# A change to a kernel

A Trainium2 kernel in raw Bass. Each change is traced through the code before it is run; then its result is given, and at the end why.

## The inputs

From the reference program:

~~~python
kernel_name = 'mk_sandwich_d1_jaxref_r4_e4b3e1'
~~~

The reference program's inputs, by name, type and shape:

~~~text
L0_attn_x: float32 [8, 512, 256]
L0_attn_W_qkv: float32 [768, 256]
L0_attn_W_o: float32 [256, 256]
L0_attn_W_LTM: float32 [16, 16, 16]
L0_attn_V_gs: float32 [16]
L0_attn_V_T0: float32 [16]
L0_attn_beta_tau: float32 [16]
L0_attn_beta_gm: float32 [16]
L0_attn_C_ch: float32 [16]
L0_attn_gamma: float32 [16]
L0_attn_alpha_ppd: float32 [1]
L0_attn_IC_threshold: float32 [1]
L0_ffn_W_fc: float32 [1024, 256]
L0_ffn_W_proj: float32 [256, 1024]
~~~

## The kernel

This version passes the check below. Parts that the changes do not touch are left out, as marked.

~~~python
from contextlib import ExitStack
import numpy as np
import concourse.bass as bass
from concourse import mybir
F32 = mybir.dt.float32
F32R = mybir.dt.float32r
BF16 = mybir.dt.bfloat16
ALU = mybir.AluOpType
ACT = mybir.ActivationFunctionType
AX = mybir.AxisListType
B, L, D, H, DK, F = 8, 512, 256, 16, 16, 1024
P = 128
KT = D // P
HALVES = KT
HH = H // HALVES
TILES = L // P
FT = F // P
GRP = 4
SLOTS = 16
HS = SLOTS // HALVES
NS = 4
NZ = 4
NV = 8
NU = 3
LN_EPS = 1e-5
STEPS, BETA, THRESHOLD = 5, 0.9, 1.0
def spike_count(y):
    mem, spikes = np.float32(0), 0
    for _ in range(STEPS):
        reset = np.float32(mem - np.float32(THRESHOLD) > 0)
        mem = np.float32(np.float32(BETA) * mem + y) - reset * np.float32(THRESHOLD)
        spikes += int(mem - np.float32(THRESHOLD) > 0)
    return spikes
def spike_drives():
    out = []
    for k in range(1, STEPS + 1):
        low, high = np.float32(0), np.float32(2)
        while np.nextafter(low, high, dtype=np.float32) < high:
            mid = np.float32((low + high) / 2)
            low, high = (mid, high) if spike_count(mid) < k else (low, mid)
        out.append(float(low))
    return out
DRIVES = spike_drives()
BELOW_ONE = float(np.nextafter(np.float32(1), np.float32(0)))
def step_features(s):
    j = s % HS
    first = j // 2 + 8 * (j % 2)
    return s // HS, (first, first + 4)
def build(nc, x, w_qkv, w_o, w_fc, w_proj, w_ltm, head_params, shared_params, ident, head_mask, pick, out):
    ctx = ExitStack()
    with ctx:
        def sb(name, shape, dt=F32):
            return ctx.enter_context(nc.sbuf_tensor(name, shape, dt))
        def ps(name, shape):
            return ctx.enter_context(nc.psum_tensor(name, shape, F32))
        def sem(name):
            return ctx.enter_context(nc.semaphore(name))
        wqkv_s = sb("wqkv_s", [P, 2, KT, 3 * D], F32R)
        wfc_s = sb("wfc_s", [P, 2, KT, F], F32R)
        wo_sb = sb("wo_sb", [P, HALVES, D])
        wproj_sb = sb("wproj_sb", [P, FT, D])
        ident_sb = sb("ident_sb", [P, P])
        mask_sb = sb("mask_sb", [P, HH])
# ... lines 64 to 82 left out
        nmr = [sb(f"nmr{i}", [P, TILES]) for i in range(4)]
        xa = sb("xa", [P, TILES, D])
        xf = sb("xf", [P, KT, L])
        xt = sb("xt", [P, 2, KT, L], F32R)
# ... lines 87 to 95 left out
        v_rows = nc.dram_tensor("v_rows", (2 * HALVES, P, L), F32, kind="Internal").ap()
        state = sb("state", [P, NS, 2, L])
        prod = sb("prod", [P, NZ, 2, L])
        yt = sb("yt", [P, HALVES, L])
        oo = sb("oo", [P, TILES, D])
        x1 = [sb(f"x1_{i}", [P, TILES, D]) for i in range(2)]
        x1f = sb("x1f", [P, KT, L])
        x1t = sb("x1t", [P, 2, KT, L], F32R)
        hr = sb("hr", [P, 2, L])
        ht = sb("ht", [P, FT, L])
        yf = sb("yf", [P, TILES, D])
        spk = sb("spk", [P, TILES, D])
        sign = sb("sign", [P, 2, STEPS, 2, D], BF16)
        drive_sb = sb("drive_sb", [P, STEPS])
# ... lines 110 to 119 left out
        S = {name: sem(name) for name in """
            x_in params_in tables_in weights_in again_in out_done
            setup_ready setup_exp centred qkv_high qkv_low wide_high wide_low tables_done setup_step
            n1_stats n1_var n1_dev n1_step n1_done  xt_turned xt_done xt_high xt_low
            k_proj k_sq k_var k_dev k_rdev k_spread k_scale k_done k_bank  v_proj v_done  q_proj q_done
            v_out hebb_done state_done prod_done sum_done y_done
            o_proj o_done n2_stats n2_var n2_dev n2_step n2_done x1_done
            n3_stats n3_var n3_dev n3_step n3_done  x1_turned x1t_done x1t_high x1t_low
            up_done relu_done h_done down_done yf_done
            sign_done count_done spk_done n4_stats n4_var n4_dev n4_step n4_done res_done""".split()}
        v_in = [sem(f"v_in{i}") for i in range(NV)]
        def at(value):
            return max(value, 0) if isinstance(value, int) else value
        def run(iteration):
            iteration(0, True, False, False, True)
            iteration(1, True, True, False, True)
            iteration(2, True, True, True, True)
            for g in range(3, B - 1):
                iteration(g, True, True, True, True)
            iteration(B - 1, True, True, True, False)
            iteration(B, False, True, True, False)
            iteration(B + 1, False, False, True, False)
            iteration(B + 2, False, False, False, False)
        def tokens(u):
            return slice(u * P, (u + 1) * P)
        def heads_inside(a):
            return a.rearrange("(h e) n -> e h n", e=DK)
        def heads_first(w):
            return w.rearrange("p (c h e) -> p c h e", h=HH, e=DK)
        def heads_last(w):
            return w.rearrange("p (c e h) -> p c h e", h=HH, e=DK)
        def by_tile(a, b):
            return a[b * L:(b + 1) * L, :].rearrange("(u p) d -> p u d", p=P)
        PASSES = ((0, 0), (0, 1), (1, 0))
        block = ctx.enter_context(nc.Block())
        @block.sync
        def _(sp):
            sp.dma_start(xa[:, :, :], by_tile(x, 0)).then_inc(S["x_in"], 16)
            sp.dma_start(ident_sb[:, :], ident).then_inc(S["tables_in"], 16)
            sp.dma_start(wqkv_raw, w_qkv.rearrange("(t p) n -> p t n", p=P)).then_inc(S["tables_in"], 16)
            sp.dma_start(mask_sb[:, :], heads_inside(head_mask)).then_inc(S["tables_in"], 16)
            sp.dma_start(wt[:, :], heads_inside(w_ltm)).then_inc(S["params_in"], 16)
            sp.dma_start(hp[:, :, :].rearrange("p n t -> p (n t)"),
                         heads_inside(head_params.rearrange("p n t -> p (n t)"))).then_inc(S["params_in"], 16)
            sp.dma_start(shp[:, :], shared_params).then_inc(S["params_in"], 16)
            sp.dma_start(wo_sb[:, :, :], w_o.rearrange("(t p) n -> p t n", p=P)).then_inc(S["weights_in"], 16)
            sp.dma_start(wfc_raw, w_fc.rearrange("(t p) n -> p t n", p=P)).then_inc(S["weights_in"], 16)
            sp.dma_start(wproj_sb[:, :, :], w_proj.rearrange("(t p) n -> p t n", p=P)).then_inc(S["weights_in"], 16)
            def load_x(b):
                sp.wait_ge(S["xt_turned"], at(KT * b))
                sp.dma_start(xa[:, :, :], by_tile(x, b)).then_inc(S["x_in"], 16)
            def store_v(b, half):
                sp.wait_ge(S["v_done"], at(2 * b + half + 1))
                sp.dma_start(v_rows[(2 * b + half) % 4], vf[:, half, :]).then_inc(S["v_out"], 16)
            def spread_v(b, s):
                half, features = step_features(s)
                if s % HS == 0:
                    sp.wait_ge(S["v_out"], 16 * (2 * b + half + 1))
                for i, d in enumerate(features):
                    n = 2 * (SLOTS * b + s) + i
                    sp.wait_ge(S["hebb_done"], at(n - NV + 1))
                    rows = v_rows[(2 * b + half) % 4, d * HH:(d + 1) * HH, :]
                    sp.dma_start(vrep[:, n % NV, :], rows.unsqueeze(0).broadcast_to([DK, HH, L])).then_inc(
                        v_in[n % NV], 16)
            def store_out(b):
                sp.wait_ge(S["res_done"], at(b + 1))
                sp.dma_start(by_tile(out, b), x1[b % 2][:, :, :]).then_inc(S["out_done"], 16)
            def load_again(b):
                sp.wait_ge(S["out_done"], at(16 * (b - 1)))
                sp.dma_start(x1[b % 2][:, :, :], by_tile(x, b)).then_inc(S["again_in"], 16)
            load_x(1)
            store_v(0, 0)
            for g in range(B):
                for s in range(SLOTS):
                    spread_v(g, s)
                    if s == 4: store_v(g, 1)
                    if s == 6 and g >= 3: store_out(g - 3)
                    if s == 8 and g >= 1: load_again(g - 1)
                    if s == 13 and g < B - 1: store_v(g + 1, 0)
                    if s == 12 and g < B - 2: load_x(g + 2)
            store_out(B - 3)
            load_again(B - 1)
            store_out(B - 2)
            store_out(B - 1)
            sp.wait_ge(S["out_done"], at(16 * B))
        @block.tensor
        def _(pe):
            def turn_x(b, t):
                pe.wait_ge(S["k_done"], at(2 * b))
                pe.wait_ge(S["xt_done"], at(KT * b + t))
                pe.wait_ge(S["n1_done"], at(TILES * (b + 1)))
                for u in range(TILES):
                    last = pe.transpose(p_a[:, tokens(u)], xa[:, u, t * P:(t + 1) * P], ident_sb[:, :])
                last.then_inc(S["xt_turned"], 1)
            def project(b, first_col, done):
                for t in range(KT):
                    for i, j in PASSES:
                        last = pe.matmul(p_a[:, :], wqkv_s[:, i, t, first_col:first_col + P], xt[:, j, t, :],
                                         start=(t == i == j == 0), stop=(t == KT - 1 and i == 1))
                last.then_inc(S[done], 1)
            def project_v(b, half):
                pe.wait_ge(S["xt_low"], at(KT * (b + 1)))
                pe.wait_ge(S["k_done"], at(2 * b + half))
                project(b, 2 * D + half * P, "v_proj")
            def project_k(b, half):
                pe.wait_ge(S["v_done"], at(2 * b + half + 1))
                project(b, D + half * P, "k_proj")
            def project_q(b, half):
                pe.wait_ge(S["k_dev"], at(2 * b + half + 1))
                project(b, half * P, "q_proj")
            def key_variance(b, half):
                pe.wait_ge(S["k_sq"], at(2 * b + half + 1))
                for u in range(TILES):
                    last = pe.matmul(p_a[:, u * HH:(u + 1) * HH], ksq[:, u * P:(u + 1) * P], mean_sb[:, :],
                                     start=True, stop=True)
                last.then_inc(S["k_var"], 1)
            def key_scale(b, half):
                pe.wait_ge(S["k_spread"], at(2 * b + half + 1))
                pe.wait_ge(S["q_done"], at(2 * b + half + 1))
                for u in range(TILES):
                    scale = krx[:, u, :, :].rearrange("p e h -> p (e h)")
                    last = pe.transpose(p_a[:, tokens(u)], scale, ident_sb[:, :])
                last.then_inc(S["k_scale"], 1)
            def sums(b, m):
                half, dl = m // 4, m % 4
                if dl == 0:
                    pe.wait_ge(S["y_done"], at(2 * b + half))
                    pe.wait_ge(S["q_done"], at(2 * b + half + 1))
                    pe.matmul(p_y[:, :], wblk[:, half, :, :].rearrange("p d h -> p (d h)"), qf[:, half, :],
                              start=True, stop=False, skip_group_check=True)
                pe.wait_ge(S["prod_done"], at(SLOTS * b + 2 * m + 2))
                for grp in range(GRP):
                    s = 2 * m + grp // 2
                    last = pe.matmul(p_y[32 * grp:32 * grp + 32, :], summer[:, half, dl, grp, :],
                                     prod[:, s % NZ, grp % 2, :], start=False, stop=(dl == 3),
                                     skip_group_check=True)
                last.then_inc(S["sum_done"], 1)
            def project_out(b, t):
                pe.wait_ge(S["relu_done"], at(FT * b - 1 + t))
                pe.wait_ge(S["y_done"], at(2 * (b + 1)))
                for i in range(2):
                    for half in range(HALVES):
                        last = pe.matmul(p_c[(t + 1) % 2][:, i * D:(i + 1) * D], yt[:, half, tokens(2 * t + i)],
                                         wo_sb[:, half, :], start=(half == 0), stop=(half == HALVES - 1))
                last.then_inc(S["o_proj"], 1)
            def down(b, u, part, next_too):
                if part == 0:
                    if u < 2:
                        if u == 0: pe.wait_ge(S["h_done"], at(FT * (b + 1)))
                        if next_too: pe.wait_ge(S["o_done"], at(2 * (b + 1) + u + 1))
                    else:
                        pe.wait_ge(S["yf_done"], at(TILES * b + u - 1))
                for f in range(part * FT // 2, (part + 1) * FT // 2):
                    last = pe.matmul(p_c[(u + 1) % 2][:, 0:D], ht[:, f, tokens(u)], wproj_sb[:, f, :],
                                     start=(f == 0), stop=(f == FT - 1))
                if part == 1:
                    last.then_inc(S["down_done"], 1)
            def count_spikes(b, pair, next_too):
                pe.wait_ge(S["sign_done"], at(2 * b + pair + 1))
                if next_too: pe.wait_ge(S["x1t_done"], at(KT * (b + 1) + pair + 1))
                for j in range(STEPS):
                    last = pe.matmul(p_c[(pair + 1) % 2][:, :], ident_b[:, :], sign[:, pair, j, :, :],
                                     start=(j == 0), stop=(j == STEPS - 1))
                last.then_inc(S["count_done"], 1)
            def turn_x1(b, t):
                pe.wait_ge(S["n3_done"], at(TILES * (b + 1)))
                pe.wait_ge(S["o_done"], at(2 * (b + 1)))
                pe.wait_ge(S["yf_done"], at(TILES * (b - 1) + 3 + t))
                for u in range(TILES):
                    last = pe.transpose(p_c[(t + 1) % 2][:, tokens(u)], oo[:, u, t * P:(t + 1) * P], ident_sb[:, :])
                last.then_inc(S["x1_turned"], 1)
            def up(b, f):
                pe.wait_ge(S["x1t_low"], at(KT * (b + 1)))
                pe.wait_ge(S["relu_done"], at(FT * b + f - 1))
                if f < 2: pe.wait_ge(S["spk_done"], at(2 * (b - 1) + f + 1))
                for t in range(KT):
                    for i, j in PASSES:
                        last = pe.matmul(p_c[(f + 1) % 2][:, :], wfc_s[:, i, t, f * P:(f + 1) * P], x1t[:, j, t, :],
                                         start=(t == i == j == 0), stop=(t == KT - 1 and i == 1))
                last.then_inc(S["up_done"], 1)
            pe.wait_ge(S["tables_in"], 48)
            turn_x(0, 0)
            turn_x(0, 1)
            pe.wait_ge(S["qkv_low"], 1)
            project_v(0, 0)
            project_k(0, 0)
            key_variance(0, 0)
            project_q(0, 0)
            key_scale(0, 0)
            pe.wait_ge(S["weights_in"], 48)
            pe.wait_ge(S["tables_done"], 1)
            pe.wait_ge(S["wide_low"], 1)
            def iteration(g, now, before, two_before, after):
                b, b1, b2 = g + 1, g - 1, g - 2
                for s in range(SLOTS):
                    if before and s in (0, 2): sums(b1, 6 + s // 2)
                    if now and s >= 4 and s % 2 == 0: sums(g, (s - 4) // 2)
                    if two_before and s == 1: up(b2, 4)
                    if now:
                        if s == 0: project_v(g, 1)
                        if s == 1: project_k(g, 1)
                        if s == 2: key_variance(g, 1)
                        if s == 3: project_q(g, 1)
                    if two_before:
                        if s == 0: up(b2, 3)
                        if s == 1: up(b2, 5)
                        if s in (2, 3): up(b2, 4 + s)
                    if before and s in (4, 5): project_out(b1, s - 4)
                    if now and s == 5: key_scale(g, 1)
                    if two_before:
                        if s in (5, 6): down(b2, 0, s - 5, before)
                        if s in (6, 7): down(b2, 1, s - 6, before)
                        if 8 <= s < 12: down(b2, s // 2 - 2, s % 2, before)
                    if before and s == 12:
                        turn_x1(b1, 0)
                        turn_x1(b1, 1)
                    if after and s == 13: key_scale(b, 0)
                    if two_before and s == 13:
                        count_spikes(b2, 0, before)
                        count_spikes(b2, 1, before)
                    if after:
                        if s in (6, 7): turn_x(b, s - 6)
                        if s == 9: project_v(b, 0)
                        if s == 10: project_k(b, 0)
                        if s == 11: key_variance(b, 0)
                        if s == 12: project_q(b, 0)
                    if before:
                        if s == 14: up(b1, 0)
                        if s == 15:
                            up(b1, 1)
                            up(b1, 2)
            run(iteration)
        @block.scalar
        def _(act):
            act.wait_ge(S["setup_ready"], 1)
            nc.scalar.activation(zt[:, :], absv[:, :], ACT.Exp, scale=-1.0).then_inc(S["setup_exp"], 1)
            act.wait_ge(S["setup_ready"], 2)
            nc.scalar.activation(ret[:, :], goc[:, :], ACT.Exp, scale=-1.0)
            nc.scalar.activation(signm[:, :], marg[:, :], ACT.Tanh).then_inc(S["setup_exp"], 1)
            def deviation(n, b):
                act.wait_ge(S[f"n{n}_var"], at(b + 1))
                eps = eps_sb[:, 1:2] if n == 4 else eps_sb[:, 0:1]
                nc.scalar.activation(dev[n - 1][:, :], moments[n - 1][:, :, 1], ACT.Sqrt, bias=eps).then_inc(S[f"n{n}_dev"], 1)
            def norm(n, b, src, dst, used, count):
                act.wait_ge(S[f"n{n}_step"], at(2 * (b + 1)))
                act.wait_ge(S[used], at(count))
                for u in range(TILES):
                    nc.scalar.activation(dst[:, u, :], src[:, u, :], ACT.Identity, scale=rdev[n - 1][:, u:u + 1],
                                         bias=nmr[n - 1][:, u:u + 1]).then_inc(S[f"n{n}_done"], 1)
            def copy(src, dst, ready, count, done):
                act.wait_ge(S[ready], at(count))
                nc.scalar.copy(dst, src).then_inc(S[done], 1)
            def norm1(b):
                norm(1, b, xa, xa, "x_in", 16 * (b + 1))
            def copy_xt(b, t):
                act.wait_ge(S["xt_low"], at(KT * (b - 1) + t + 1))
                copy(p_a[:, :], xf[:, t, :], "xt_turned", KT * b + t + 1, "xt_done")
                copy(xf[:, t, :], xt[:, 0, t, :], "xt_done", KT * b + t + 1, "xt_high")
            def square_k(b, half):
                act.wait_ge(S["k_proj"], at(2 * b + half + 1))
                act.wait_ge(S["k_done"], at(2 * b + half))
                nc.scalar.copy(kc[:, :], p_a[:, :])
                nc.scalar.activation(ksq[:, :], p_a[:, :], ACT.Square).then_inc(S["k_sq"], 1)
            def key_deviation(b, half):
                act.wait_ge(S["k_var"], at(2 * b + half + 1))
                nc.scalar.activation(kdev[:, :], p_a[:, 0:TILES * HH], ACT.Sqrt, bias=eps_sb[:, 0:1]).then_inc(
                    S["k_dev"], 1)
            def spread_k(b, half):
                act.wait_ge(S["k_rdev"], at(2 * b + half + 1))
                act.wait_ge(S["k_scale"], at(2 * b + half))
                scale = krd[:, :].rearrange("p (u h) -> p u h", h=HH).unsqueeze(2)
                nc.scalar.copy(krx[:, :, :, :], scale.broadcast_to([P, TILES, DK, HH])).then_inc(S["k_spread"], 1)
            def copy_v(b, half):
                act.wait_ge(S["v_out"], at(16 * (2 * (b - 1) + half + 1)))
                copy(p_a[:, :], vf[:, half, :], "v_proj", 2 * b + half + 1, "v_done")
            def copy_key(b, half):
                act.wait_ge(S["hebb_done"], DK * (2 * b + half))
                copy(kf[:, :], p_k[:, :], "k_done", 2 * b + half + 1, "k_bank")
            def copy_q(b, half):
                act.wait_ge(S["prod_done"], at(SLOTS * (b - 1) + HS * (half + 1)))
                copy(p_a[:, :], qf[:, half, :], "q_proj", 2 * b + half + 1, "q_done")
            def copy_y(b, half):
                act.wait_ge(S["o_proj"], at(2 * b))
                copy(p_y[:, :], yt[:, half, :], "sum_done", HS * b + 4 * (half + 1), "y_done")
            def copy_o(b, t):
                act.wait_ge(S["x1_turned"], at(KT * b))
                copy(p_c[(t + 1) % 2][:, :], oo[:, 2 * t:2 * t + 2, :].rearrange("p u d -> p (u d)"), "o_proj",
                     2 * b + t + 1, "o_done")
            def copy_x1t(b, t):
                act.wait_ge(S["x1t_low"], at(KT * (b - 1) + t + 1))
                copy(p_c[(t + 1) % 2][:, :], x1f[:, t, :], "x1_turned", KT * b + t + 1, "x1t_done")
                copy(x1f[:, t, :], x1t[:, 0, t, :], "x1t_done", KT * b + t + 1, "x1t_high")
            def hidden(b, f):
                act.wait_ge(S["up_done"], at(FT * b + f + 1))
                act.wait_ge(S["h_done"], at(FT * b + f - 1))
                nc.scalar.activation(hr[:, f % 2, :], p_c[(f + 1) % 2][:, :], ACT.Relu).then_inc(S["relu_done"], 1)
                act.wait_ge(S["relu_done"], at(FT * b + f + 1))
                nc.scalar.activation(ht[:, f, :], hr[:, f % 2, :], ACT.Square).then_inc(S["h_done"], 1)
            def copy_yf(b, u):
                act.wait_ge(S["sign_done"], at(2 * (b - 1) + u // 2 + 1))
                copy(p_c[(u + 1) % 2][:, 0:D], yf[:, u, :], "down_done", TILES * b + u + 1, "yf_done")
            def signs(b, pair):
                act.wait_ge(S["yf_done"], at(TILES * b + 2 * (pair + 1)))
                act.wait_ge(S["count_done"], at(2 * (b - 1) + pair + 1))
                for j in range(STEPS):
                    last = nc.scalar.activation(sign[:, pair, j, :, :], yf[:, 2 * pair:2 * pair + 2, :], ACT.Sign,
                                                bias=drive_sb[:, j:j + 1], scale=BELOW_ONE)
                last.then_inc(S["sign_done"], 1)
            def copy_count(b, pair):
                act.wait_ge(S["res_done"], at(b))
                copy(p_c[(pair + 1) % 2][:, :], spk[:, 2 * pair:2 * pair + 2, :].rearrange("p u d -> p (u d)"),
                     "count_done", 2 * b + pair + 1, "spk_done")
            deviation(1, 0)
            norm1(0)
            act.wait_ge(S["centred"], KT)
            for t in range(KT):
                nc.scalar.copy(heads_last(wqkv_s[:, 0, t, 0:2 * D]), heads_first(wqkv_raw[:, t, 0:2 * D]))
            nc.scalar.copy(wqkv_s[:, 0, :, 2 * D:3 * D], wqkv_raw[:, :, 2 * D:3 * D]).then_inc(S["qkv_high"], 1)
            copy_xt(0, 0)
            copy_xt(0, 1)
            copy_v(0, 0)
            square_k(0, 0)
            key_deviation(0, 0)
            copy_q(0, 0)
            spread_k(0, 0)
            copy_key(0, 0)
            act.wait_ge(S["weights_in"], 48)
            nc.scalar.copy(wfc_s[:, 0, :, :], wfc_raw).then_inc(S["wide_high"], 1)
            def iteration(g, now, before, two_before, after):
                b, b1, b2, b3 = g + 1, g - 1, g - 2, g - 3
                for s in range(SLOTS):
                    if before and now and s == 0: copy_key(g, 0)
                    if b3 >= 0 and s == 0: deviation(4, b3)
                    if b3 >= 0 and s == 1: norm(4, b3, spk, spk, "res_done", b3)
                    if now and s == HS: copy_key(g, 1)
                    if now and s == 0: copy_v(g, 1)
                    if two_before and s == 0: hidden(b2, 3)
                    if two_before and s == 1: hidden(b2, 4)
                    if now and s == 1: square_k(g, 1)
                    if two_before and s == 1: hidden(b2, 5)
                    if now and s == 2: key_deviation(g, 1)
                    if before and s == 3: copy_y(b1, 1)
                    if now and s == 3: copy_q(g, 1)
                    if now and s == 4: spread_k(g, 1)
                    if two_before and s in (2, 3): hidden(b2, 4 + s)
                    if after and s == 3: deviation(1, b)
                    if before and s in (4, 5): copy_o(b1, s - 4)
                    if after and s == 5: norm1(b)
                    if before and s == 6: deviation(2, b1)
                    if two_before and s == 6: copy_yf(b2, 0)
                    if before and s == 8: norm(2, b1, oo, oo, "x1_done", b1)
                    if two_before and s in (7, 9, 11): copy_yf(b2, (s - 5) // 2)
                    if after and s == 9: copy_v(b, 0)
                    if two_before and s == 9: signs(b2, 0)
                    if two_before and s == 13: signs(b2, 1)
                    if after and s in (6, 7): copy_xt(b, s - 6)
                    if before and s == 10: deviation(3, b1)
                    if now and s == 11: copy_y(g, 0)
                    if after and s == 10: square_k(b, 0)
                    if before and s == 11: norm(3, b1, x1[b1 % 2], oo, "x1_done", b1 + 1)
                    if before and s == 12:
                        copy_x1t(b1, 0)
                        copy_x1t(b1, 1)
                    if after and s == 11: key_deviation(b, 0)
                    if after and s == 12:
                        copy_q(b, 0)
                        spread_k(b, 0)
                    if two_before and s == 13:
                        copy_count(b2, 0)
                        copy_count(b2, 1)
                    if before and s == 14: hidden(b1, 0)
                    if before and s == 15:
                        hidden(b1, 1)
                        hidden(b1, 2)
            run(iteration)
        @block.vector
        def _(dve):
            v = nc.vector
            steps = [0]
            def step(ins):
                steps[0] += 1
                ins.then_inc(S["setup_step"], 1)
                dve.wait_ge(S["setup_step"], steps[0])
            def statistics(n, b, src, ready, count):
                dve.wait_ge(S[ready], at(count))
                dve.wait_ge(S[f"n{n}_var"], at(b))
                for u in range(TILES):
                    last = v.bn_stats(stats[n - 1][:, u, :], src[:, u, :])
                last.then_inc(S[f"n{n}_stats"], 1)
                dve.wait_ge(S[f"n{n}_stats"], at(b + 1))
                dve.wait_ge(S[f"n{n}_step"], at(2 * b))
                for u in range(TILES):
                    last = v.bn_aggr(moments[n - 1][:, u, :], stats[n - 1][:, u, :])
                last.then_inc(S[f"n{n}_var"], 1)
            def scales(n, b):
                dve.wait_ge(S[f"n{n}_dev"], at(b + 1))
                dve.wait_ge(S[f"n{n}_done"], at(TILES * b))
                v.reciprocal(rdev[n - 1][:, :], dev[n - 1][:, :]).then_inc(S[f"n{n}_step"], 1)
                dve.wait_ge(S[f"n{n}_step"], at(2 * b + 1))
                for u in range(TILES):
                    last = v.tensor_scalar(nmr[n - 1][:, u:u + 1], moments[n - 1][:, u, 0:1], rdev[n - 1][:, u:u + 1],
                                           -1.0, ALU.mult, ALU.mult)
                last.then_inc(S[f"n{n}_step"], 1)
            def key_reciprocal(b, half):
                dve.wait_ge(S["k_dev"], at(2 * b + half + 1))
                dve.wait_ge(S["k_spread"], at(2 * b + half))
                v.reciprocal(krd[:, :], kdev[:, :]).then_inc(S["k_rdev"], 1)
            def norm_k(b, half):
                dve.wait_ge(S["k_scale"], at(2 * b + half + 1))
                dve.wait_ge(S["k_bank"], at(2 * b + half))
                v.tensor_tensor(kf[:, :], p_a[:, :], kc[:, :], ALU.mult).then_inc(S["k_done"], 1)
            def hebbian(b, s, i):
                n = 2 * (SLOTS * b + s) + i
                dve.wait_ge(v_in[n % NV], 16 * (n // NV + 1))
                dve.wait_ge(S["state_done"], at(n - NU + 1))
                if s % HS == 0 and i == 0:
                    dve.wait_ge(S["k_bank"], at(2 * b + s // HS + 1))
                v.tensor_tensor(p_u[n % NU][:, :], vrep[:, n % NV, :], p_k[:, :], ALU.mult).then_inc(
                    S["hebb_done"], 1)
            def scan(b, s, i):
                half, features = step_features(s)
                r = half * DK + features[i]
                n = 2 * (SLOTS * b + s) + i
                dve.wait_ge(S["hebb_done"], n + 1)
                if i == 0:
                    dve.wait_ge(S["prod_done"], at(SLOTS * b + s + 1 - NS))
                v.tensor_tensor_scan(state[:, s % NS, i, :], ret[:, r:r + 1].broadcast_to([P, L]),
                                     p_u[n % NU][:, :], 0.0, ALU.mult, ALU.add).then_inc(S["state_done"], 1)
# ... lines 548 to 551 left out
            step(v.memset(summer[:, :, :, :, :], 0.0))
            statistics(1, 0, xa, "x_in", 16)
            dve.wait_ge(S["params_in"], 48)
            step(v.tensor_tensor(gvt[:, :], hp[:, 0, :], hp[:, 1, :], ALU.subtract))
# ... lines 556 to 578 left out
            last.then_inc(S["setup_ready"], 1)
            scales(1, 0)
            dve.wait_ge(S["tables_in"], 48)
            kw = wqkv_raw[:, :, D:2 * D].rearrange("p t (h e) -> p t h e", e=DK)
# ... lines 583 to 611 left out
            norm_k(0, 0)
            mask = mask_sb[:, :].unsqueeze(1)
            for half in range(HALVES):
                hs = slice(half * DK, (half + 1) * DK)
                v.tensor_tensor(wblk[:, half, :, :], mask.broadcast_to([P, DK, HH]),
                                wt[:, hs].unsqueeze(2).broadcast_to([P, DK, HH]), ALU.mult)
                for dl in range(4):
                    by_group = coef[:, hs].rearrange("p (g l) -> p g l", g=GRP)[:, :, dl]
                    last = v.tensor_tensor(summer[:, half, dl, :, dl * HH:(dl + 1) * HH],
                                           mask.broadcast_to([P, GRP, HH]),
                                           by_group.unsqueeze(2).broadcast_to([P, GRP, HH]), ALU.mult)
            last.then_inc(S["tables_done"], 1)
            dve.wait_ge(S["tables_done"], 1)
            def iteration(g, now, before, two_before, after):
                b, b1, b3 = g + 1, g - 1, g - 3
                for s in range(SLOTS):
                    first = s % HS == 0
                    if now and not first: hebbian(g, s, 0)
                    if s > 0 and now: scan(g, s - 1, 1)
                    if s == 0 and before: scan(b1, SLOTS - 1, 1)
                    if b3 >= 0 and s == 0: statistics(4, b3, spk, "spk_done", 2 * (b3 + 1))
                    if before and s == 8: scales(2, b1)
                    if now:
                        if first: hebbian(g, s, 0)
                        hebbian(g, s, 1)
                        scan(g, s, 0)
                    if after and s == 2: statistics(1, b, xa, "x_in", 16 * (b + 1))
                    if b3 >= 0 and s == 1: scales(4, b3)
                    if now and s == 4: key_reciprocal(g, 1)
                    if now and s == 6: norm_k(g, 1)
                    if after and s == 4: scales(1, b)
                    if before and s == 6: statistics(2, b1, oo, "o_done", 2 * (b1 + 1))
                    if before and s == 10: statistics(3, b1, x1[b1 % 2], "x1_done", b1 + 1)
                    if before and s == 11: scales(3, b1)
                    if after and s == 12: key_reciprocal(b, 0)
                    if after and s == 14: norm_k(b, 0)
            run(iteration)
        @block.gpsimd
        def _(pool):
            p = nc.gpsimd
            def read(b, s):
                pool.wait_ge(S["state_done"], at(2 * (SLOTS * b + s + 1)))
                pool.wait_ge(S["sum_done"], at(HS * b + s // 2 - 1))
                if s % HS == 0:
                    pool.wait_ge(S["q_done"], at(2 * b + s // HS + 1))
                p.tensor_tensor(prod[:, s % NZ, :, :], state[:, s % NS, :, :],
                                qf[:, s // HS, :].unsqueeze(1).broadcast_to([P, 2, L]), ALU.mult).then_inc(
                    S["prod_done"], 1)
            def add_attention(b):
                pool.wait_ge(S["n2_done"], at(TILES * (b + 1)))
                pool.wait_ge(S["again_in"], at(16 * (b + 1)))
                p.tensor_tensor(x1[b % 2][:, :, :], x1[b % 2][:, :, :], oo[:, :, :], ALU.add).then_inc(S["x1_done"], 1)
            def add_feed_forward(b):
                pool.wait_ge(S["n4_done"], at(TILES * (b + 1)))
                p.tensor_tensor(x1[b % 2][:, :, :], x1[b % 2][:, :, :], spk[:, :, :], ALU.add).then_inc(S["res_done"], 1)
            def rest(value, high, low, ready, count, done):
                pool.wait_ge(S[ready], at(count))
                p.tensor_tensor(low, value, high.bitcast(F32), ALU.subtract).then_inc(S[done], 1)
            def low_x(b, t):
                rest(xf[:, t, :], xt[:, 0, t, :], xt[:, 1, t, :], "xt_high", KT * b + t + 1, "xt_low")
            def low_x1(b, t):
                rest(x1f[:, t, :], x1t[:, 0, t, :], x1t[:, 1, t, :], "x1t_high", KT * b + t + 1, "x1t_low")
            low_x(0, 0)
            low_x(0, 1)
            rest(wfc_raw, wfc_s[:, 0, :, :], wfc_s[:, 1, :, :], "wide_high", 1, "wide_low")
            pool.wait_ge(S["wide_low"], 1)
            def iteration(g, now, before, two_before, after):
                b, b1, b3 = g + 1, g - 1, g - 3
                for s in range(SLOTS):
                    if s > 0 and now: read(g, s - 1)
                    if s == 0 and before: read(b1, SLOTS - 1)
                    if b3 >= 0 and s == 2: add_feed_forward(b3)
                    if before and s == 9: add_attention(b1)
                    if after and s in (7, 8): low_x(b, s - 7)
                    if before and s == 13:
                        low_x1(b1, 0)
                        low_x1(b1, 1)
            run(iteration)
def constants():
    ident = np.eye(P, dtype=np.float32)
    head_of = np.arange(P) // DK
    head_mask = (head_of[:, None] == np.arange(HH)[None, :]).astype(np.float32)
    pick = np.zeros((P, DK, P), np.float32)
    for d in range(DK):
        pick[d * HH + head_of, d, np.arange(P)] = 1.0
    return ident, head_mask, pick
def kernel(**inputs):
    import concourse.bacc as _bacc
    from concourse import mybir as _mybir
    from concourse.bass_utils import run_bass_kernel_spmd as _run
    a = {k: np.asarray(v) for k, v in inputs.items()}
    def by_value_feature(w):
        return w.reshape(HALVES, HH, DK, -1).transpose(0, 2, 1, 3).reshape(D, -1)
# ... lines 705 to 717 left out
    }
    nc = _bacc.Bacc("TRN2", target_bir_lowering=False, num_devices=1)
    arrays, args = {}, []
    for name, value in given.items():
        value = np.ascontiguousarray(value)
        arrays[f"in_{name}"] = value
        args.append(nc.dram_tensor(f"in_{name}", value.shape, _mybir.dt.from_np(value.dtype),
                                   kind="ExternalInput").ap())
    out = nc.dram_tensor("out", (B * L, D), _mybir.dt.float32, kind="ExternalOutput").ap()
# ... lines 727 to 730 left out
~~~

## The check

Each version is built for the chip and then run in the instruction-level simulator with its race detector on. The run must end, and the outputs must be finite and agree with the reference within bounds. A version can fail by a data race, a semaphore race, a deadlock, NaN or inf, wrong values, a read of memory that it has not written, or a refusal by the build. The simulator fills memory that was never written with NaN and refuses most reads of bytes that still belong to an earlier tile.

## Change 1, to the kernel above

~~~diff
--- before.py
+++ after.py
@@ -139,7 +139,6 @@
             iteration(B - 1, True, True, True, False)
             iteration(B, False, True, True, False)
             iteration(B + 1, False, False, True, False)
-            iteration(B + 2, False, False, False, False)
         def tokens(u):
             return slice(u * P, (u + 1) * P)
         def heads_inside(a):
@@ -193,8 +192,8 @@
                 for s in range(SLOTS):
                     spread_v(g, s)
                     if s == 4: store_v(g, 1)
-                    if s == 6 and g >= 3: store_out(g - 3)
-                    if s == 8 and g >= 1: load_again(g - 1)
+                    if s == 2 and g >= 3: store_out(g - 3)
+                    if s == 5 and g >= 1: load_again(g - 1)
                     if s == 13 and g < B - 1: store_v(g + 1, 0)
                     if s == 12 and g < B - 2: load_x(g + 2)
             store_out(B - 3)
@@ -255,28 +254,24 @@
                                      skip_group_check=True)
                 last.then_inc(S["sum_done"], 1)
             def project_out(b, t):
-                pe.wait_ge(S["relu_done"], at(FT * b - 1 + t))
+                pe.wait_ge(S["yf_done"], at(TILES * (b - 1) + 3 + t))
                 pe.wait_ge(S["y_done"], at(2 * (b + 1)))
                 for i in range(2):
                     for half in range(HALVES):
                         last = pe.matmul(p_c[(t + 1) % 2][:, i * D:(i + 1) * D], yt[:, half, tokens(2 * t + i)],
                                          wo_sb[:, half, :], start=(half == 0), stop=(half == HALVES - 1))
                 last.then_inc(S["o_proj"], 1)
-            def down(b, u, part, next_too):
-                if part == 0:
-                    if u < 2:
-                        if u == 0: pe.wait_ge(S["h_done"], at(FT * (b + 1)))
-                        if next_too: pe.wait_ge(S["o_done"], at(2 * (b + 1) + u + 1))
-                    else:
-                        pe.wait_ge(S["yf_done"], at(TILES * b + u - 1))
-                for f in range(part * FT // 2, (part + 1) * FT // 2):
+            def down(b, u):
+                if u == 0: pe.wait_ge(S["h_done"], at(FT * (b + 1)))
+                if u >= 2: pe.wait_ge(S["yf_done"], at(TILES * b + u - 1))
+                for f in range(FT):
                     last = pe.matmul(p_c[(u + 1) % 2][:, 0:D], ht[:, f, tokens(u)], wproj_sb[:, f, :],
                                      start=(f == 0), stop=(f == FT - 1))
-                if part == 1:
-                    last.then_inc(S["down_done"], 1)
+                last.then_inc(S["down_done"], 1)
             def count_spikes(b, pair, next_too):
                 pe.wait_ge(S["sign_done"], at(2 * b + pair + 1))
                 if next_too: pe.wait_ge(S["x1t_done"], at(KT * (b + 1) + pair + 1))
+                else: pe.wait_ge(S["yf_done"], at(TILES * b + 3 + pair))
                 for j in range(STEPS):
                     last = pe.matmul(p_c[(pair + 1) % 2][:, :], ident_b[:, :], sign[:, pair, j, :, :],
                                      start=(j == 0), stop=(j == STEPS - 1))
@@ -284,7 +279,6 @@
             def turn_x1(b, t):
                 pe.wait_ge(S["n3_done"], at(TILES * (b + 1)))
                 pe.wait_ge(S["o_done"], at(2 * (b + 1)))
-                pe.wait_ge(S["yf_done"], at(TILES * (b - 1) + 3 + t))
                 for u in range(TILES):
                     last = pe.transpose(p_c[(t + 1) % 2][:, tokens(u)], oo[:, u, t * P:(t + 1) * P], ident_sb[:, :])
                 last.then_inc(S["x1_turned"], 1)
@@ -312,42 +306,35 @@
             def iteration(g, now, before, two_before, after):
                 b, b1, b2 = g + 1, g - 1, g - 2
                 for s in range(SLOTS):
-                    if before and s in (0, 2): sums(b1, 6 + s // 2)
+                    if before and s in (0, 1): sums(b1, 6 + s)
                     if now and s >= 4 and s % 2 == 0: sums(g, (s - 4) // 2)
-                    if two_before and s == 1: up(b2, 4)
                     if now:
                         if s == 0: project_v(g, 1)
                         if s == 1: project_k(g, 1)
                         if s == 2: key_variance(g, 1)
-                        if s == 3: project_q(g, 1)
-                    if two_before:
-                        if s == 0: up(b2, 3)
-                        if s == 1: up(b2, 5)
-                        if s in (2, 3): up(b2, 4 + s)
-                    if before and s in (4, 5): project_out(b1, s - 4)
+                    if two_before and s in (0, 1): down(b2, 2 + s)
+                    if before and s == 2:
+                        project_out(b1, 0)
+                        project_out(b1, 1)
+                    if now and s == 3: project_q(g, 1)
                     if now and s == 5: key_scale(g, 1)
-                    if two_before:
-                        if s in (5, 6): down(b2, 0, s - 5, before)
-                        if s in (6, 7): down(b2, 1, s - 6, before)
-                        if 8 <= s < 12: down(b2, s // 2 - 2, s % 2, before)
-                    if before and s == 12:
-                        turn_x1(b1, 0)
-                        turn_x1(b1, 1)
-                    if after and s == 13: key_scale(b, 0)
-                    if two_before and s == 13:
-                        count_spikes(b2, 0, before)
-                        count_spikes(b2, 1, before)
                     if after:
                         if s in (6, 7): turn_x(b, s - 6)
                         if s == 9: project_v(b, 0)
                         if s == 10: project_k(b, 0)
                         if s == 11: key_variance(b, 0)
                         if s == 12: project_q(b, 0)
-                    if before:
-                        if s == 14: up(b1, 0)
-                        if s == 15:
-                            up(b1, 1)
-                            up(b1, 2)
+                        if s == 13: key_scale(b, 0)
+                    if before and s == 8:
+                        turn_x1(b1, 0)
+                        turn_x1(b1, 1)
+                    if two_before and s == 9:
+                        count_spikes(b2, 0, before)
+                        count_spikes(b2, 1, before)
+                    if before and 9 <= s < 13:
+                        up(b1, 2 * (s - 9))
+                        up(b1, 2 * (s - 9) + 1)
+                    if before and s in (13, 14): down(b1, s - 13)
             run(iteration)
         @block.scalar
         def _(act):
@@ -446,51 +433,58 @@
             act.wait_ge(S["weights_in"], 48)
             nc.scalar.copy(wfc_s[:, 0, :, :], wfc_raw).then_inc(S["wide_high"], 1)
             def iteration(g, now, before, two_before, after):
-                b, b1, b2, b3 = g + 1, g - 1, g - 2, g - 3
+                b, b1, b2 = g + 1, g - 1, g - 2
                 for s in range(SLOTS):
-                    if before and now and s == 0: copy_key(g, 0)
-                    if b3 >= 0 and s == 0: deviation(4, b3)
-                    if b3 >= 0 and s == 1: norm(4, b3, spk, spk, "res_done", b3)
-                    if now and s == HS: copy_key(g, 1)
-                    if now and s == 0: copy_v(g, 1)
-                    if two_before and s == 0: hidden(b2, 3)
-                    if two_before and s == 1: hidden(b2, 4)
-                    if now and s == 1: square_k(g, 1)
-                    if two_before and s == 1: hidden(b2, 5)
-                    if now and s == 2: key_deviation(g, 1)
-                    if before and s == 3: copy_y(b1, 1)
-                    if now and s == 3: copy_q(g, 1)
-                    if now and s == 4: spread_k(g, 1)
-                    if two_before and s in (2, 3): hidden(b2, 4 + s)
-                    if after and s == 3: deviation(1, b)
-                    if before and s in (4, 5): copy_o(b1, s - 4)
-                    if after and s == 5: norm1(b)
-                    if before and s == 6: deviation(2, b1)
-                    if two_before and s == 6: copy_yf(b2, 0)
-                    if before and s == 8: norm(2, b1, oo, oo, "x1_done", b1)
-                    if two_before and s in (7, 9, 11): copy_yf(b2, (s - 5) // 2)
+                    if s == 0:
+                        if now and before: copy_key(g, 0)
+                        if two_before: copy_yf(b2, 1)
+                        if now: copy_v(g, 1)
+                        if two_before: signs(b2, 0)
+                    if s == 1:
+                        if now: square_k(g, 1)
+                        if two_before: copy_yf(b2, 2)
+                    if s == 2:
+                        if before: copy_y(b1, 1)
+                        if two_before: copy_yf(b2, 3)
+                        if now: key_deviation(g, 1)
+                        if after: deviation(1, b)
+                        if before:
+                            copy_o(b1, 0)
+                            copy_o(b1, 1)
+                    if s == 3:
+                        if now: copy_q(g, 1)
+                        if after: norm1(b)
+                        if before: deviation(2, b1)
+                    if s == 4:
+                        if now: spread_k(g, 1)
+                        if before: norm(2, b1, oo, oo, "x1_done", b1)
+                    if two_before and s == 5: signs(b2, 1)
+                    if s == 6:
+                        if after: copy_xt(b, 0)
+                        if before: deviation(3, b1)
+                    if s == 8:
+                        if now: copy_key(g, 1)
+                        if after: copy_xt(b, 1)
+                        if before:
+                            norm(3, b1, x1[b1 % 2], oo, "x1_done", b1 + 1)
+                            copy_x1t(b1, 0)
+                            copy_x1t(b1, 1)
                     if after and s == 9: copy_v(b, 0)
-                    if two_before and s == 9: signs(b2, 0)
-                    if two_before and s == 13: signs(b2, 1)
-                    if after and s in (6, 7): copy_xt(b, s - 6)
-                    if before and s == 10: deviation(3, b1)
+                    if two_before and s == 9:
+                        copy_count(b2, 0)
+                        copy_count(b2, 1)
+                    if after and s == 10: square_k(b, 0)
                     if now and s == 11: copy_y(g, 0)
-                    if after and s == 10: square_k(b, 0)
-                    if before and s == 11: norm(3, b1, x1[b1 % 2], oo, "x1_done", b1 + 1)
-                    if before and s == 12:
-                        copy_x1t(b1, 0)
-                        copy_x1t(b1, 1)
                     if after and s == 11: key_deviation(b, 0)
                     if after and s == 12:
                         copy_q(b, 0)
                         spread_k(b, 0)
-                    if two_before and s == 13:
-                        copy_count(b2, 0)
-                        copy_count(b2, 1)
-                    if before and s == 14: hidden(b1, 0)
-                    if before and s == 15:
-                        hidden(b1, 1)
-                        hidden(b1, 2)
+                    if two_before and s == 12: deviation(4, b2)
+                    if before and 9 <= s < 13:
+                        hidden(b1, 2 * (s - 9))
+                        hidden(b1, 2 * (s - 9) + 1)
+                    if two_before and s == 13: norm(4, b2, spk, spk, "res_done", b2)
+                    if before and s == 14: copy_yf(b1, 0)
             run(iteration)
         @block.vector
         def _(dve):
@@ -623,27 +617,27 @@
             last.then_inc(S["tables_done"], 1)
             dve.wait_ge(S["tables_done"], 1)
             def iteration(g, now, before, two_before, after):
-                b, b1, b3 = g + 1, g - 1, g - 3
+                b, b1, b2 = g + 1, g - 1, g - 2
                 for s in range(SLOTS):
                     first = s % HS == 0
                     if now and not first: hebbian(g, s, 0)
                     if s > 0 and now: scan(g, s - 1, 1)
                     if s == 0 and before: scan(b1, SLOTS - 1, 1)
-                    if b3 >= 0 and s == 0: statistics(4, b3, spk, "spk_done", 2 * (b3 + 1))
-                    if before and s == 8: scales(2, b1)
+                    if after and s == 0: statistics(1, b, xa, "x_in", 16 * (b + 1))
                     if now:
                         if first: hebbian(g, s, 0)
                         hebbian(g, s, 1)
                         scan(g, s, 0)
-                    if after and s == 2: statistics(1, b, xa, "x_in", 16 * (b + 1))
-                    if b3 >= 0 and s == 1: scales(4, b3)
+                    if after and s == 2: scales(1, b)
+                    if before and s == 3: statistics(2, b1, oo, "o_done", 2 * (b1 + 1))
                     if now and s == 4: key_reciprocal(g, 1)
+                    if before and s == 4: scales(2, b1)
                     if now and s == 6: norm_k(g, 1)
-                    if after and s == 4: scales(1, b)
-                    if before and s == 6: statistics(2, b1, oo, "o_done", 2 * (b1 + 1))
-                    if before and s == 10: statistics(3, b1, x1[b1 % 2], "x1_done", b1 + 1)
-                    if before and s == 11: scales(3, b1)
+                    if before and s == 6: statistics(3, b1, x1[b1 % 2], "x1_done", b1 + 1)
+                    if before and s == 7: scales(3, b1)
+                    if two_before and s == 11: statistics(4, b2, spk, "spk_done", 2 * (b2 + 1))
                     if after and s == 12: key_reciprocal(b, 0)
+                    if two_before and s == 13: scales(4, b2)
                     if after and s == 14: norm_k(b, 0)
             run(iteration)
         @block.gpsimd
@@ -676,16 +670,16 @@
             rest(wfc_raw, wfc_s[:, 0, :, :], wfc_s[:, 1, :, :], "wide_high", 1, "wide_low")
             pool.wait_ge(S["wide_low"], 1)
             def iteration(g, now, before, two_before, after):
-                b, b1, b3 = g + 1, g - 1, g - 3
+                b, b1, b2 = g + 1, g - 1, g - 2
                 for s in range(SLOTS):
                     if s > 0 and now: read(g, s - 1)
                     if s == 0 and before: read(b1, SLOTS - 1)
-                    if b3 >= 0 and s == 2: add_feed_forward(b3)
-                    if before and s == 9: add_attention(b1)
+                    if before and s == 5: add_attention(b1)
                     if after and s in (7, 8): low_x(b, s - 7)
-                    if before and s == 13:
+                    if before and s == 9:
                         low_x1(b1, 0)
                         low_x1(b1, 1)
+                    if two_before and s == 14: add_feed_forward(b2)
             run(iteration)
 def constants():
     ident = np.eye(P, dtype=np.float32)
~~~

### Trace

1. Hunks in order.
- `run`: drops `iteration(B + 2, ...)`.
- SP: `store_out(g - 3)` moves from s=6 to s=2, `load_again(g - 1)` from s=8 to s=5 (`x1`, `res_done`, `out_done`, `again_in`).
- `project_out`: the `relu_done` wait becomes `yf_done >= 4(b-1)+3+t` (`p_c`).
- `down`: one piece, no `o_done` wait. `count_spikes`: new `yf_done` wait when `next_too` is false.
- `turn_x1`: the `yf_done` wait is removed.
- The PE, ACT, DVE and Pool schedules are reordered; stage 4 moves from b3 to b2.

The allocations of `p_a`, `p_c`, `p_y` are left out; the index `(x+1) % 2` shows two `p_c` buffers. Below, c1 is `p_c[1]` and c0 is `p_c[0]`.

2. New PE use of `p_c` in iteration g, with b1=g-1, b2=g-2: s0 `down(b2,2)` c1; s1 `down(b2,3)` c0; s2 `project_out(b1,0/1)` c1, c0; s8 `turn_x1` c1, c0; s9 `count_spikes(b2,0/1)` c1, c0; s9-12 `up(b1,0..7)`, even f c1, odd f c0; s13 `down(b1,0)` c1; s14 `down(b1,1)` c0. Does each write wait for the previous reader of its buffer?
- `down(b,2)` waits `yf_done >= 4b+1`, the copy `copy_yf(b,0)` out of c1; `down(b,3)` waits 4b+2, the copy of c0.
- `project_out(b,t)` waits 4(b-1)+3+t, which is `copy_yf(b-1,2+t)`. For b=0 the values are -1 and 0, clamped to 0, and `p_c` is still unused.
- `turn_x1(b)` waits `o_done >= 2(b+1)`, both `copy_o`.
- `count_spikes` waits `x1t_done >= 2(b+1)+pair+1`; at g=9, b2=7, it waits `yf_done >= 31, 32`, and 32 is the total of 8x4 copies.
- `up(b,f)` waits `relu_done >= 8b+f-1`, the Relu of f-2; for f<2 also `spk_done >= 2(b-1)+f+1`. For b=0, `x1t_low >= 2` follows `xt_high`-style copies `copy_x1t`, which read c1 and c0 first.
- `down(b,0)` waits `h_done >= 8(b+1)`; Square 7 waits `relu_done >= 8b+8`, covering Relu 6 and 7, so `down(b,1)` is covered as well.
Every `p_c` write has its closing wait.

3. Is `ht` overwritten while `down` reads it? `hidden(b+1,f)` waits `up_done >= 8(b+1)+f+1`; `up(b+1,·)` at s9 follows `down(b,3)` at s1. The Trainium skill, PSUM page, states that matmuls start and complete in program order. That order protects `ht`.

4. `oo`, `yf`, `sign`, `spk`. `copy_o(b)` waits `x1_turned >= 2b`. `norm(3,b)` waits `x1_done >= b+1`, after `add_attention` read `oo`. `copy_yf(b,u)` waits `sign_done >= 2(b-1)+u//2+1`; `signs(b-1,0)` and `signs(b-1,1)` stand at s0 and s5 of iteration b+1, ahead of `copy_yf(b,0)` at s14. `signs(b,0)` needs `count_done >= 2(b-1)+1`, raised at s9 one iteration earlier. `copy_count(b)` needs `res_done >= b`, from `add_feed_forward(b-1)` at s14 of the previous iteration. All of these can be met.

5. Tail. Without iteration 10, batch 7 gets `down(7,0/1)` and `copy_yf(7,0)` at g=8, the rest and `add_feed_forward(7)` at g=9, so `res_done` reaches 8 for `store_out(7)`. `load_again(7)` needs `out_done >= 96`: stores 0..4 in the loop and `store_out(5)` give six, 96.

6. SP moves. At g=3 s2 `store_out(0)` needs `res_done >= 1`, Pool iteration 2 s14, which needs from SP only DMAs issued earlier. At g=3 s5 `load_again(2)` needs `out_done >= 16`, one store in flight. `add_attention(b1)` at Pool s5 waits `again_in`; SP reaches its s5 after `hebb_done >= n-7`, DVE slot 2, and `v_done` for `store_v(g,1)`, ACT s0. No cycle forms here.

7. Attention side, slots 0 to 5. ACT s2 `copy_y(b1,1)` needs `sums(b1,7)` at PE s1, whose `prod_done >= 16(b1+1)` comes from Pool s0. PE s2 `project_out` needs `copy_y` and `copy_yf(b2,3)`, both early in ACT s2. `key_deviation` needs `key_variance`, ahead of `project_out` on PE. ACT s3 `norm1(b)` needs `scales(1,b)` at DVE s2, which needs `deviation(1,b)` at ACT s2; `deviation(2)` needs DVE s3, which needs `copy_o`. ACT s4 `spread_k` needs `key_reciprocal` at DVE s4, ahead of `scales(2)`, which needs ACT s3. PE s4 `sums(g,0)` needs `y_done >= 2g` and `prod_done >= 16g+2`, both from earlier slots. Each wait points backwards.

8. Slots 6 to 8. `copy_xt(b,1)` moves from ACT s7 to s8, behind `copy_key(g,1)`, while Pool keeps `low_x(b,1)` at s8. Is there a cycle? At g=0:
- ACT s6 `copy_xt(1,0)` needs `turn_x(1,0)`, which waits `k_done >= 2`, `norm_k(0,1)` at DVE s6, which needs `key_scale(0,1)` at PE s5. Met.
- ACT s8 `copy_key(0,1)` waits `hebb_done >= 16*1`: hebbians n=0..15, ending at DVE s7. Hebbian 15 needs scan 12 on DVE and `vrep`. `scan(0,7,0)` needs `prod_done >= 4`, Pool s4. Pool s7 `low_x(1,0)` needs only ACT s6.
- Then `copy_xt(1,1)` needs PE s7 `turn_x(1,1)`, which waits `xt_done >= 3`, met. DVE s8 waits `k_bank >= 2`, given by `copy_key` first in ACT s8.
- Pool s8 `read(g,7)` precedes `low_x(b,1)`; PE s8 `sums(g,2)` needs `prod_done >= 16g+6`, Pool s6.
For g>=1, ACT s6 `deviation(3)` needs DVE s6 `statistics(3)`, which needs `add_attention` at Pool s5, which needs `norm(2)` at ACT s4. DVE s7 `scales(3)` comes after hebbian 15. ACT s8 `norm(3)` feeds PE s8 `turn_x1`, then `copy_x1t`. The cycle does not close.

9. Slots 9 to 15. PE s9: `project_v(b,0)` needs `low_x(b,1)`; ACT s9 takes `copy_v`, `copy_count`, `hidden` in PE's order. `up(b1,0)` needs `low_x1` at Pool s9, behind `read(g,8)`, which needs `state_done >= 2(16g+9)`, DVE s9 `scan(g,8,1)`, and `sum_done >= 8g+3`, PE s8. Neither waits on PE s9. PE s10 `sums(g,3)` needs Pool s8. ACT s11 `copy_y(g,0)` needs `sum_done >= 8g+4`, PE s10. PE s12 `sums(g,4)` needs `copy_y` and `prod_done >= 16g+10`, Pool s10. ACT s12 `spread_k(b,0)` needs DVE s12 `key_reciprocal`, behind `statistics(4)` at s11, whose `spk_done` comes from ACT s9. `norm(4)` at ACT s13 needs DVE s13 `scales(4)`, fed by `deviation(4)` at ACT s12. Pool s14 `read(g,13)` needs DVE s14 and `sums(g,4)`; `add_feed_forward` needs ACT s13. DVE s14 `norm_k` needs `key_scale` at PE s13. All waits resolve.

10. `p_a`. PE order of its users is unchanged: v, k, variance, q, scale, turns. Their waits (`k_done`, `v_done`, `k_sq`, `k_dev`, `q_done`, `xt_done`) are untouched. `project_v(b,0)` waits `xt_low >= 2(b+1)`, behind `copy_xt(b,1)` reading `p_a`. `xa`: `statistics(1,b)` at DVE s0 waits `x_in >= 16(b+1)`, loaded at SP s12 of the earlier round; `load_x(b)` waits `xt_turned >= 2b`.

11. Same-engine neighbours on ACT. `signs(b2,0)` waits `yf_done >= 4b+2`; `norm(3,b)` overwrites `oo` after `x1_done`, which follows `n2_done`. `norm(2)` in place follows `n2_step`, downstream of `o_done`. `x1[b%2]` reload waits the store of b-2.

12. Weighing. No fault certain on every schedule was found, and no cycle in the new slot order. The riskiest new accesses are the transposes of `turn_x1` into `p_c` without the `yf_done` wait, closed by `pe.wait_ge(S["o_done"], at(2 * (b + 1)))`, since `project_out` took over the `yf_done` wait, and `down(b,1)` with no wait of its own, closed through `h_done`. A residual risk is a detector demanding a tighter edge. The version is expected to pass.

Verdict before the run: it passes the check (chance of passing: 80 in 100).

### Result

The version passed the check. It also gave the right result on a Trainium2 chip.

## Why change 1 passed

A near version deadlocked:

~~~text
DeadlockException: Deadlock detected!
simulate(): machine quiescent with 6 timeline(s) still parked — deadlock:
  Core 0: ACT waits for PE, PE waits for ACT.
  Core 0: ACT is stuck at I-3069 (TensorCopy, kernel.py:358): o_proj (Sem143) is 3 and must be >= 4. PE I-1131 (Matmult, kernel.py:261) would add 1, but comes 4 instructions after I-1127, where PE is stuck; 12 more instructions would add to it.
  Core 0: PE is stuck at I-1127 (EventSemaphore, just before kernel.py:261): yf_done (Sem164) is 3 and must be >= 4. ACT I-3072 (TensorCopy, kernel.py:358) would add 1, but comes 2 instructions after I-3069, where ACT is stuck; 28 more instructions would add to it.
[cut]
~~~

From that version to this one:

~~~diff
--- before.py
+++ after.py
@@ -446,4 +446,5 @@
                     if s == 2:
                         if before: copy_y(b1, 1)
+                        if two_before: copy_yf(b2, 3)
                         if now: key_deviation(g, 1)
                         if after: deviation(1, b)
@@ -451,5 +452,4 @@
                             copy_o(b1, 0)
                             copy_o(b1, 1)
-                        if two_before: copy_yf(b2, 3)
                     if s == 3:
                         if now: copy_q(g, 1)
~~~

The near version breaks in ACT slot 2. The change gives `project_out` the wait `pe.wait_ge(S["yf_done"], at(TILES * (b - 1) + 3 + t))`, so `project_out(b1, 1)` needs `copy_yf(b2, 3)`, while `copy_o(b1, 1)` needs that projection. The rule comes from the code: an engine stopped at a wait does not reach its later instructions, so the copy that feeds PE must stand ahead of the copy that PE feeds. The line `if two_before: copy_yf(b2, 3)` ahead of both `copy_o` calls keeps this order. The earlier kernel had no tie to `copy_yf` here: `project_out` waited on `relu_done`, raised by `hidden` at ACT s2 and s3, ahead of `copy_o` at s4 and s5.

The near version puts that line after `copy_o(b1, 1)`. At g=2, `project_out(1, 1)` waits for `yf_done >= 4*0+3+1 = 4`, and the three copies `copy_yf(0, 0..2)` give 3, as at I-1127. `copy_o(1, 1)` waits for `o_proj >= 2*1+1+1 = 4`, with 3 reached, as at I-3069. I-1131 is the last of the four matmuls of that projection, and I-3072 is likely `copy_yf(0, 3)`. The totals agree: 3+1+12 = 16 projections and 3+1+28 = 32 copies. The near version on a chip: not run.

The trace in hindsight. Step 7 decided it: "`project_out` needs `copy_y` and `copy_yf(b2,3)`, both early in ACT s2", with the count `4(b-1)+3+t` from step 2. Step 12 ranked `turn_x1` and `down(b,1)` as riskiest and left this ordering out.

Step 6 is false in "`hebb_done >= n-7`, DVE slot 2": at g=0, s=5, i=1, n is 11 and the wait is 4, met by hebbians 0 to 3, the last at DVE slot 1.

Steps 1 and 2 rested on left-out allocations for two separate `p_c` buffers. The run settles step 12's doubt about the detector: it reported no race.

To carry over. When a reschedule moves a buffer-free wait onto another PE stage, as `yf_done` onto `project_out` here, find the ACT copy that raises that count and check that it stands ahead of every ACT copy that waits on that stage, at the first iteration where the count is above zero.
